# A change to a kernel

A Trainium2 kernel in raw Bass. Each change is traced through the code before it is run; then its result is given, and at the end why.

## The inputs

From the reference program:

~~~python
kernel_name = 'mk_decoder_postln_d1_seqx_r4_7f59ad'
~~~

The reference program's inputs, by name, type and shape:

~~~text
x: float32 [1, 2048, 256]
ctx_1024: float32 [1, 1601, 256]
itok_BxS_8_8191: int32 [1, 2048]
itok_BxS2_1_8191: int32 [1, 1601]
mask_BxSxS2_if1: int32 [1, 2048, 1601]
L0_attn_W_in: float32 [1024, 256]
L0_attn_conv_w: float32 [512, 4]
L0_attn_conv_b: float32 [512]
L0_attn_W_x: float32 [48, 512]
L0_attn_W_dt: float32 [512, 16]
L0_attn_dt_bias: float32 [512]
L0_attn_A_log: float32 [512, 16]
L0_attn_D_skip: float32 [512]
L0_attn_W_out: float32 [256, 512]
L0_xattn_W_q: float32 [256, 256]
L0_xattn_W_k: float32 [256, 256]
L0_xattn_W_v: float32 [256, 256]
L0_xattn_W_o: float32 [256, 256]
L0_ffn_wf: float32 [256, 256]
L0_ffn_uf: float32 [256, 256]
L0_ffn_bf: float32 [256]
L0_ffn_wi: float32 [256, 256]
L0_ffn_ui: float32 [256, 256]
L0_ffn_bi: float32 [256]
L0_ffn_wc: float32 [256, 256]
L0_ffn_uc: float32 [256, 256]
L0_ffn_bc: float32 [256]
L0_ffn_wo: float32 [256, 256]
L0_ffn_uo: float32 [256, 256]
L0_ffn_bo: float32 [256]
L0_ffn_in_c: float32 [256]
~~~

## The kernel

This version passes the check below. Parts that the changes do not touch are left out, as marked.

~~~python
import concourse.bass as bass
from concourse import mybir
from contextlib import ExitStack
F32 = mybir.dt.float32
BF16 = mybir.dt.bfloat16
I32 = mybir.dt.int32
ALU = mybir.AluOpType
ACT = mybir.ActivationFunctionType
AX = mybir.AxisListType
P = 128
L = 2048
D = 256
# ... lines 13 to 15 left out
TAPS = 4
S2 = 1601
H = 16
HD = D // H
CH = 512
NC = L // CH
LT = CH // P
DB = DI // P
DK = D // P
KT = (S2 + P - 1) // P
KLAST = S2 - (KT - 1) * P
HG = 4
G = H // HG
# ... lines 29 to 36 left out
MSTEP = 400
MASKED = 2.0 ** 100
def wait_alone(eng, sem, value, passed):
    eng.wait_ge(sem, value)
    eng.sem_inc(passed, 1)
def keys_values(nc, io, keep, inputs, delta, scratch):
    with ExitStack() as ctx:
        sb = lambda n, s, t=F32: ctx.enter_context(nc.sbuf_tensor(n, s, t))
        sem = lambda n: ctx.enter_context(nc.semaphore(n))
        ps = [ctx.enter_context(nc.psum_tensor(f"kv_ps{i}", [P, 512], F32)) for i in range(8)]
        flat = delta[:].rearrange("p d n -> p (d n)")
# ... lines 48 to 57 left out
        loaded, pos_loaded = sem("kv_loaded"), sem("pos_loaded")
        ctx_loaded = [sem(f"context{n}_loaded") for n in range(4)]
        k_done, v_done, k1_done, r_done, k2_done, k3_done = (sem(n) for n in (
            "k_done", "v_done", "k1_done", "krest_done", "k2_done", "k3_done"))
        v_out, v1_set, bias_step, stored = sem("v_out"), sem("v1_set"), sem("bias_step"), sem("kv_stored")
# ... lines 63 to 65 left out
        with nc.Block() as block:
            @block.sync
            def _(sp):
                sp.dma_start(wk[:], io["WkT"].rearrange("(k p) n -> p k n", p=P)).then_inc(loaded, 16)
                sp.dma_start(pos[:], io["kpos"].broadcast_to([H, S2])).then_inc(pos_loaded, 16)
# ... lines 71 to 75 left out
                sp.dma_start(keep["ident"][:], io["ident"]).then_inc(pos_loaded, 16)
# ... lines 77 to 82 left out
                sp.dma_start(scratch["kbd"].rearrange("j h n -> h j n"), kbpart[:]).then_inc(stored, 16)
# ... lines 84 to 86 left out
            def _(pool):
                pool.memset(V1[:, :, :, HD:], 0.0).then_inc(v1_set, 1)
                pool.wait_ge(v1_set, 1)
                pool.memset(V1[:, :, :, HD:HD + 1], 1.0).then_inc(v1_set, 1)
            @block.tensor
            def _(pe):
                pe.wait_ge(loaded, 32)
                for u, (m, n) in enumerate(units):
                    lo, w = cuts[n]
# ... lines 96 to 100 left out
                for t in range(KT):
                    rows = P if t < KT - 1 else KLAST
                    if t < 8:
                        pe.wait_ge(r_done, t + 1)
# ... lines 105 to 110 left out
            def second(act, u):
                m, n = units[u]
                lo, w = cuts[n]
                act.wait_ge(r_done, u + 1)
                act.copy(kpart[:, m, 1, lo:lo + w], krest[:, m, lo:lo + w]).then_inc(k2_done, 1)
            @block.scalar
            def _(act):
                for u, (m, n) in enumerate(units):
                    lo, w = cuts[n]
                    act.wait_ge(k_done, u + 1)
                    act.copy(kpart[:, m, 0, lo:lo + w], ps[u][:, 0:w]).then_inc(k1_done, 1)
# ... lines 122 to 124 left out
                for t in range(KT):
                    rows = P if t < KT - 1 else KLAST
                    act.wait_ge(v_done, t + 1)
                    act.copy(V1[0:rows, t, :, 0:HD],
                             ps[t % 8][0:rows, 0:D].rearrange("p (h e) -> p h e", h=H)).then_inc(v_out, 1)
            @block.vector
            def _(dve):
# ... lines 132 to 134 left out
                dve.tensor_reduce(pmax[:], kb[:], AX.X, ALU.max).then_inc(bias_step, 1)
# ... lines 136 to 145 left out
                for u, (m, n) in enumerate(units):
                    lo, w = cuts[n]
                    dve.wait_ge(k1_done, u + 1)
                    dve.tensor_tensor(krest[:, m, lo:lo + w], ps[u][:, 0:w], kpart[:, m, 0, lo:lo + w],
                                      ALU.subtract).then_inc(r_done, 1)
                for u, (m, n) in enumerate(units):
                    lo, w = cuts[n]
                    dve.wait_ge(k2_done, u + 1)
                    dve.tensor_tensor(kpart[:, m, 2, lo:lo + w], krest[:, m, lo:lo + w],
                                      kpart[:, m, 1, lo:lo + w], ALU.subtract).then_inc(k3_done, 1)
def input_buffers(nc, ctx, duT):
    sb = lambda n, s: ctx.enter_context(nc.sbuf_tensor(n, s, F32))
# ... lines 158 to 163 left out
    buffers["loaded"] = ctx.enter_context(nc.semaphore("in_weights"))
    buffers["x_loaded"] = [ctx.enter_context(nc.semaphore(n)) for n in ("xT_even", "xT_odd")]
# ... lines 166 to 181 left out
def ssm_inputs(nc, io, keep, inputs, ssm, scratch):
    with ExitStack() as ctx:
        sb = lambda n, s, t=F32: ctx.enter_context(nc.sbuf_tensor(n, s, t))
        sem = lambda n: ctx.enter_context(nc.semaphore(n))
        ps = [ctx.enter_context(nc.psum_tensor(f"in_ps{i}", [P, 512], F32)) for i in range(8)]
# ... lines 187 to 192 left out
        gate = keep["y"][:, 2 * DB:4 * DB, :].rearrange("p (a d) n -> p a d n", a=2)
# ... lines 194 to 198 left out
        st = [sem("u_gate_stored_even"), sem("u_gate_stored_odd")]
# ... lines 200 to 202 left out
        s = {n: sem(n) for n in names}
        delta, duT, bc, A = ssm["delta"], ssm["duT"], ssm["bc"], ssm["A"]
        NU = 2 * DB
        halves = (slice(0, DB // 2), slice(DB // 2, DB))
        def tok(c):
            return slice(c * CH, (c + 1) * CH)
        with nc.Block() as block:
            @block.sync
            def _(sp):
# ... lines 212 to 215 left out
                for c in range(NC):
# ... lines 217 to 219 left out
                    sp.dma_start(scratch["ud"][c], u[:, c % 2]).then_inc(st[c % 2], 16)
                    sp.wait_ge(s["inproj_out"], NU * (c + 1))
                    sp.dma_start(scratch["gd"][c], gate[:, c % 2]).then_inc(st[c % 2], 16)
# ... lines 223 to 225 left out
            def _(pe):
                ring = [0]
                def bank():
# ... lines 229 to 232 left out
                    return ps[6 + r % 2]
                def inproj(c, half):
                    pe.wait_ge(xl[c % 2], 16 * (c // 2 + 1))
                    for m in range(half * DB, (half + 1) * DB):
# ... lines 237 to 239 left out
                        for k in range(DK):
                            mm = pe.matmul(ps[j % 4][:], w_in[:, k, m * P:(m + 1) * P], xT[:, c % 2, k, :],
                                           start=(k == 0), stop=(k == DK - 1))
                        mm.then_inc(s["inproj_done"], 1)
                def transpose_du(c):
                    pe.wait_ge(s["du_done"], 2 * (c + 1))
                    for t in range(LT):
                        b = bank()
                        for d in range(DB):
                            mm = pe.transpose(b[:, d * P:(d + 1) * P], du[:, d, t * P:(t + 1) * P], keep["ident"][:])
# ... lines 250 to 253 left out
                for c in range(NC):
# ... lines 255 to 259 left out
                    for k in range(DB):
                        mm = pe.matmul(ps[4][0:R + 2 * NS, :], w_x[:, k, :], u[:, c % 2, k, :],
# ... lines 262 to 267 left out
                    for t in range(LT):
                        mm = pe.transpose(ps[5][:, t * n:(t + 1) * n], xdbc[:, t * P:(t + 1) * P],
                                          keep["ident"][0:n, 0:n])
# ... lines 271 to 281 left out
            def _(act):
                ring = [0]
                def bank():
# ... lines 285 to 287 left out
                    return ps[6 + r % 2]
                def proj_out(c):
                    for m in range(DB):
# ... lines 291 to 295 left out
                        act.copy(proj[:, c % 2, m, HALO:], ps[j % 4][:]).then_inc(s["inproj_out"], 1)
                def gate_out(c):
                    for m in range(DB):
# ... lines 299 to 302 left out
                        act.activation(gate[:, c % 2, m, :], ps[j % 4][:], ACT.Silu).then_inc(s["inproj_out"], 1)
# ... lines 304 to 311 left out
                for c in range(NC):
# ... lines 313 to 323 left out
                    act.copy(xdbc[:], ps[4][0:R + 2 * NS, :]).then_inc(s["xdbc_out"], 1)
# ... lines 325 to 352 left out
            def _(dve):
# ... lines 354 to 356 left out
                def convolve(c):
# ... lines 358 to 360 left out
                    for k in reversed(range(TAPS)):
                        for m in range(DB):
                            step = TAPS * DB * c + DB * (TAPS - 1 - k) + m
                            src = proj[:, c % 2, m, k:k + CH]
                            if k == TAPS - 1:
                                dve.wait_ge(s["inproj_out"], NU * c + m + 1)
                                dve.tensor_scalar(conv[:, m, :], src, cw[:, m, k:k + 1], cb[:, m:m + 1],
                                                  ALU.mult, ALU.add).then_inc(s["conv_step"], 1)
                            else:
                                dve.wait_ge(s["conv_step"], step - DB + 1)
                                dve.scalar_tensor_tensor(conv[:, m, :], src, cw[:, m, k:k + 1], conv[:, m, :],
                                                         ALU.mult, ALU.add).then_inc(s["conv_step"], 1)
                convolve(0)
                for c in range(NC):
# ... lines 375 to 377 left out
                    dve.tensor_copy(bc[:, LT * c:LT * (c + 1), :],
                                    ps[5][:, 0:LT * (R + 2 * NS)].rearrange("p (t n) -> p t n", t=LT)).then_inc(
                        s["bc_out"], 1)
                    for i, half in enumerate(halves):
# ... lines 382 to 384 left out
                        dve.tensor_scalar(onep[:, half], small[:, half], 1.0, None, ALU.add).then_inc(
                            s["one_plus"], 1)
                        dve.wait_ge(s["one_plus"], 2 * c + i + 1)
                        dve.scalar_tensor_tensor(small[:, half], onep[:, half], -1.0, small[:, half], ALU.add,
                                                 ALU.subtract).then_inc(s["lost"], 1)
                    for i, half in enumerate(halves):
# ... lines 391 to 394 left out
                        dve.tensor_tensor(delta[:, half, tok(c)], delta[:, half, tok(c)], onep[:, half],
                                          ALU.add).then_inc(s["delta_step"], 1)
# ... lines 397 to 401 left out
def ssm_scan(nc, io, keep, ssm, early, scratch):
    with ExitStack() as ctx:
        sb = lambda n, s, t=F32: ctx.enter_context(nc.sbuf_tensor(n, s, t))
        sem = lambda n: ctx.enter_context(nc.semaphore(n))
        bps = [ctx.enter_context(nc.psum_tensor(f"b_ps{i}", [P, CH], F32)) for i in range(DB)]
        hps = [ctx.enter_context(nc.psum_tensor(f"h_ps{i}", [P, DI], F32)) for i in range(LT)]
# ... lines 408 to 410 left out
        MH = (S2 + 1) // 2
        MT = 2 * (L // P)
# ... lines 413 to 415 left out
        delta, duT, bc, A, y = ssm["delta"], ssm["duT"], ssm["bc"], ssm["A"], keep["y"]
        passed, bT_set, dA_set, b_in, scan_done, h_in, y_step, y_zero = (sem(n) for n in (
            "units_started", "bT_set", "dA_set", "b_in", "scan_done", "h_in", "y_step", "y_zero"))
        m_ld = [sem("mask_even"), sem("mask_odd")]
        m_st = [sem("masked_stored_even"), sem("masked_stored_odd")]
        m_is, m_add, m_cnt = sem("mask_zeros"), sem("mask_added"), sem("mask_counted")
# ... lines 422 to 428 left out
        with nc.Block() as block:
            def part(t, array):
                lo, hi = t % 2 * MH, min(S2, (t % 2 + 1) * MH)
                return array[t // 2 * P:(t // 2 + 1) * P, lo:hi], hi - lo
            def store(sp, t):
                sp.wait_ge(m_is, t + 1)
                tile, width = part(t, scratch["md"])
                sp.dma_start(tile, mz[:, t % 2, 0:width]).then_inc(m_st[t % 2], 16)
            @block.sync
            def _(sp):
                for t in range(MT):
# ... lines 440 to 445 left out
                    if t == 2:
                        load_early(nc, sp, io, scratch, early)
# ... lines 448 to 451 left out
            def _(pool):
                pool.memset(macc[:], 0.0).then_inc(m_add, 1)
                for t in range(MT):
# ... lines 455 to 463 left out
                    pool.tensor_tensor(macc[:, 0:width], macc[:, 0:width], mz[:, t % 2, 0:width],
                                       ALU.add).then_inc(m_add, 1)
# ... lines 466 to 480 left out
            def _(pe):
                def transpose_b(n, c):
                    first = isinstance(n, int) and n == 0 and c == 0
                    pe.wait_ge(bT_set, after(n, c, 4))
                    for d in range(DB):
                        if not first:
                            pe.wait_ge(scan_done, after(n, c, d - 3))
                        for t in range(LT):
                            mm = pe.transpose(bps[d][:, t * P:(t + 1) * P], bT[:, c % 2, t, d * P:(d + 1) * P],
                                              keep["ident"][:])
                        mm.then_inc(b_in, 1)
                def transpose_h(n, c):
                    first = isinstance(n, int) and n == 0 and c == 0
                    pe.wait_ge(scan_done, after(n, c, 4))
                    for t in range(LT):
                        if not first:
                            pe.wait_ge(y_step, after(n, c, t - 3))
                        for d in range(DB):
                            mm = pe.transpose(hps[t][:, d * P:(d + 1) * P], h[:, c % 2, d, t * P:(t + 1) * P],
                                              keep["ident"][:])
# ... lines 501 to 511 left out
            def _(dve):
                dve.memset(y[:], 0.0).then_inc(y_zero, 1)
                dve.wait_ge(y_zero, 1)
                def add_up(n, c, t):
                    dve.wait_ge(h_in, after(n, c, t + 1))
                    dve.scalar_tensor_tensor(y[:, LT * c + t, :], hps[t][:], bc[:, LT * c + t, bass.ds(n + CN, 1)],
                                             y[:, LT * c + t, :], ALU.mult, ALU.add).then_inc(y_step, 1)
                def scan(n, c, d):
# ... lines 520 to 526 left out
                    dve.tensor_tensor_scan(h[:, c % 2, d, :], dA[:, c % 2, d, :], bps[d][:], start,
                                           ALU.mult, ALU.add).then_inc(scan_done, 1)
# ... lines 529 to 547 left out
                dve.tensor_reduce(keep["zeros"][:], macc[:], AX.X, ALU.add).then_inc(m_cnt, 1)
class Norm:
    def __init__(self, nc, ctx, name):
        sb = lambda n, s: ctx.enter_context(nc.sbuf_tensor(name + n, s, F32))
# ... lines 552 to 554 left out
        self.step = ctx.enter_context(nc.semaphore(name + "_step"))
        self.root = ctx.enter_context(nc.semaphore(name + "_root"))
        self.steps = 2 * LT + 2
    def vector(self, dve, c, r, out, ready, inc):
        base = self.steps * c
        dve.wait_ge(*ready)
        for t in range(LT):
            dve.bn_stats(self.stats[:, t, :], r(t)).then_inc(self.step, 1)
        for t in range(LT):
            dve.wait_ge(self.step, base + t + 1)
            dve.bn_aggr(self.mv[:, t, :], self.stats[:, t, :]).then_inc(self.step, 1)
        dve.wait_ge(self.step, base + 2 * LT)
        dve.tensor_scalar(self.std[:], self.mv[:, :, 1], EPS, None, ALU.add).then_inc(self.step, 1)
        dve.wait_ge(self.root, c + 1)
        dve.reciprocal(self.std[:], self.std[:]).then_inc(self.step, 1)
        dve.wait_ge(self.step, base + 2 * LT + 2)
# ... lines 571 to 573 left out
    def scalar(self, act, c):
        act.wait_ge(self.step, self.steps * c + 2 * LT + 1)
        act.activation(self.std[:], self.std[:], ACT.Sqrt).then_inc(self.root, 1)
def early_buffers(nc, ctx):
    b = {n: ctx.enter_context(nc.sbuf_tensor(n, shape, F32)) for n, shape in (
        ("w_out", [P, DB, D]), ("wq", [P, DK, D]), ("dskip", [P, DB]), ("u", [P, DB, CH]), ("gate", [P, DB, CH]))}
    b["weights_loaded"] = ctx.enter_context(nc.semaphore("out_weights"))
    b["ug_loaded"] = [ctx.enter_context(nc.semaphore(n)) for n in ("ug_even", "ug_odd")]
    return b
def load_early(nc, sp, io, scratch, b):
    wl = b["weights_loaded"]
    sp.dma_start(b["w_out"][:], io["WoutT"].rearrange("(k p) n -> p k n", p=P)).then_inc(wl, 16)
# ... lines 586 to 588 left out
    sp.dma_start(b["u"][:], scratch["ud"][0]).then_inc(b["ug_loaded"][0], 16)
    sp.dma_start(b["gate"][:], scratch["gd"][0]).then_inc(b["ug_loaded"][0], 16)
def load_keys(eng, io, keep, scratch, g):
    Kg, k_ld = keep["Kg"][g], keep["keys_loaded"][g]
    for j, part in enumerate(KPART):
        src = scratch["kd"][part, g * HG * HD:(g + 1) * HG * HD, :]
        eng.dma_start(Kg[j * HD:(j + 1) * HD], src.rearrange("(h e) n -> e h n", h=HG)).then_inc(k_ld, 16)
    eng.dma_start(Kg[ONES0:ROWS_A], scratch["kbd"][:, g * HG:(g + 1) * HG, :]).then_inc(k_ld, 16)
    eng.dma_start(Kg[ROWS_A:ROWS_B], io["ones"]).then_inc(k_ld, 16)
def ssm_output(nc, io, keep, early, scratch):
    with ExitStack() as ctx:
        sb = lambda n, s, t=F32: ctx.enter_context(nc.sbuf_tensor(n, s, t))
        sem = lambda n: ctx.enter_context(nc.semaphore(n))
        ps = [ctx.enter_context(nc.psum_tensor(f"out_ps{i}", [P, 512], F32)) for i in range(8)]
        w_out, wq, dskip, wl, ld = (early[n] for n in ("w_out", "wq", "dskip", "weights_loaded", "ug_loaded"))
        x = sb("x_res", [P, 2, LT, D])
        u = [early["u"], sb("u_odd", [P, DB, CH])]
        gate = [early["gate"], sb("gate_odd", [P, DB, CH])]
        yg = sb("yg", [P, 2, DB, CH])
        r1 = sb("r1", [P, 2, LT, D])
        x1 = sb("x1", [P, 2, LT, D])
# ... lines 610 to 614 left out
        st = [sem("x1q_even"), sem("x1q_odd")]
        norm = Norm(nc, ctx, "n1")
        names = ("yT_done", "skip_done", "yg_done", "proj_done", "r_done", "x1_done", "x1T_in", "x1T_done", "q_in",
                 "q_out", "q1_done", "qrest_done", "q2_done", "q3_done", "flag_in", "flag_set", "ones_set")
        s = {n: sem(n) for n in names}
        y = keep["y"]
        with nc.Block() as block:
            @block.gpsimd
            def _(pool):
                for v in ld:
                    pool.wait_ge(v, 48 * (NC // 2))
                for g in range(2):
                    load_keys(pool, io, keep, scratch, g)
            @block.sync
            def _(sp):
                def load(c):
                    if c >= 2:
                        sp.wait_ge(s["yg_done"], c - 1)
                        sp.wait_ge(s["r_done"], 2 * (c - 1))
                    if c:
                        sp.dma_start(u[c % 2][:], scratch["ud"][c]).then_inc(ld[c % 2], 16)
                        sp.dma_start(gate[c % 2][:], scratch["gd"][c]).then_inc(ld[c % 2], 16)
                    sp.dma_start(x[:, c % 2], io["x"][c * CH:(c + 1) * CH, :].rearrange(
                        "(t p) n -> p t n", p=P)).then_inc(ld[c % 2], 16)
                def store_q(c):
                    sp.wait_ge(s["q3_done"], DK * (c + 1))
                    for m in range(DK):
                        sp.dma_start(scratch["qd"][:, m * P:(m + 1) * P, c * CH:(c + 1) * CH].rearrange(
# ... lines 643 to 645 left out
                for c in range(NC):
# ... lines 647 to 649 left out
                    sp.dma_start(scratch["x1d"][c * CH:(c + 1) * CH, :].rearrange("(t p) n -> p t n", p=P),
# ... lines 651 to 658 left out
            def _(pe):
                def transpose_y(c):
                    for d in range(DB):
                        if c:
                            pe.wait_ge(s["skip_done"], DB * (c - 1) + d + 1)
                        for t in range(LT):
                            mm = pe.transpose(ps[d][:, t * P:(t + 1) * P], y[:, LT * c + t, d * P:(d + 1) * P],
                                              keep["ident"][:])
                        mm.then_inc(s["yT_done"], 1)
                pe.wait_ge(s["ones_set"], 1)
                pe.matmul(ps[7][0:1, 0:1], keep["zeros"][:], ones[:], start=True, stop=True).then_inc(s["flag_in"], 1)
                pe.wait_ge(wl, 48)
                def out_proj(c):
                    pe.wait_ge(s["yg_done"], c + 1)
                    for t in range(LT):
                        if c and t % 2 == 0:
                            pe.wait_ge(s["r_done"], 2 * (c - 1) + t // 2 + 1)
                        for k in range(DB):
                            mm = pe.matmul(ps[4 + t // 2][:, (t % 2) * D:(t % 2 + 1) * D],
                                           yg[:, c % 2, k, t * P:(t + 1) * P], w_out[:, k, :],
                                           start=(k == 0), stop=(k == DB - 1))
                        mm.then_inc(s["proj_done"], 1)
                def q_proj(c):
# ... lines 682 to 686 left out
                    for k in range(DK):
                        for t in range(LT):
                            mm = pe.transpose(ps[6 + k][:, t * P:(t + 1) * P], x1[:, c % 2, t, k * P:(k + 1) * P],
                                              keep["ident"][:])
                        mm.then_inc(s["x1T_in"], 1)
                    pe.wait_ge(s["x1T_done"], DK * (c + 1))
                    for m in range(DK):
                        for k in range(DK):
                            mm = pe.matmul(ps[6 + m][:], wq[:, k, m * P:(m + 1) * P], x1T[:, k, :],
# ... lines 696 to 707 left out
            def _(act):
                def first_part(c):
                    for k in range(DK):
# ... lines 711 to 713 left out
                        act.copy(x1T[:, k, :], ps[6 + k][:]).then_inc(s["x1T_done"], 1)
                    for m in range(DK):
# ... lines 716 to 720 left out
                        act.mul(qs[:, m, :], ps[6 + m][:], float(HD) ** -0.5).then_inc(s["q_out"], 1)
# ... lines 722 to 734 left out
            def _(dve):
                dve.memset(ones[:], 1.0).then_inc(s["ones_set"], 1)
                dve.wait_ge(s["flag_in"], 1)
                dve.tensor_scalar(keep["flag"][:], ps[7][0:1, 0:1], 1.0, None, ALU.min).then_inc(s["flag_set"], 1)
                dve.wait_ge(wl, 48)
                def skip_gate(c):
                    dve.wait_ge(ld[c % 2], 48 * (c // 2 + 1))
                    if c >= 2:
                        dve.wait_ge(s["proj_done"], LT * (c - 1))
                    for d in range(DB):
                        dve.wait_ge(s["yT_done"], DB * c + d + 1)
                        dve.scalar_tensor_tensor(yg[:, c % 2, d, :], u[c % 2][:, d, :], dskip[:, d:d + 1], ps[d][:],
                                                 ALU.mult, ALU.add).then_inc(s["skip_done"], 1)
                    dve.wait_ge(s["skip_done"], DB * (c + 1))
                    dve.tensor_tensor(yg[:, c % 2], yg[:, c % 2], gate[c % 2][:], ALU.mult).then_inc(s["yg_done"], 1)
                def residual(c):
                    if c >= 2:
                        dve.wait_ge(s["x1_done"], LT * (c - 1))
                    for i in range(2):
                        dve.wait_ge(s["proj_done"], LT * c + 2 * (i + 1))
                        dve.tensor_tensor(r1[:, c % 2, 2 * i:2 * i + 2, :],
                                          ps[4 + i][:].rearrange("p (t n) -> p t n", t=2),
                                          x[:, c % 2, 2 * i:2 * i + 2, :], ALU.add).then_inc(s["r_done"], 1)
                def first_norm(c):
# ... lines 759 to 761 left out
                    norm.vector(dve, c, lambda t: r1[:, c % 2, t, :], lambda t: x1[:, c % 2, t, :],
                                (s["r_done"], 2 * (c + 1)), s["x1_done"])
# ... lines 764 to 772 left out
                        dve.tensor_tensor(qpart[:, m, 2, :], qrest[:, m, :], qpart[:, m, 1, :],
                                          ALU.subtract).then_inc(s["q3_done"], 1)
                skip_gate(0)
                residual(0)
                for c in range(NC):
                    if c + 1 < NC:
                        skip_gate(c + 1)
                    first_norm(c)
                    if c:
                        split_q(c - 1)
# ... lines 783 to 789 stand in the diff
        pA = [ctx.enter_context(nc.psum_tensor(f"max_ps{i}", [P, 2, 512], F32)) for i in range(2)]
        pB = [ctx.enter_context(nc.psum_tensor(f"exp_ps{i}", [P, CH], F32)) for i in range(3)]
        pX = ctx.enter_context(nc.psum_tensor("pv_ps", [P, CH], F32))
        Kg, k_ld = keep["Kg"], keep["keys_loaded"]
        Qg = [sb(f"Qg{g}", [ROWS_B, HG, CH], BF16) for g in range(G)]
        PB = 4
        PT = sb("PT", [P, PB, HG, CH])
        NM = HG * LT
        half = sb("half", [P, 2, NM, 2])
# ... lines 799 to 804 left out
        V1 = keep["V1"]
        q_ld = [sem(f"Q{g}_loaded") for g in range(G)]
        m_ld = [sem(f"M{g}_loaded") for g in range(G)]
        names = ("mask_loaded", "q_ones", "a_done", "a_max", "half_step", "mT_done", "mT_read",
                 "m_step", "b_done", "exp_done", "pv_done", "x_out", "neg_loaded",
                 "x_started", "loads_started", "guards_started", "parts_started")
        s = {n: sem(n) for n in names}
        UA = 2 * NM
        UH = UA // 2
        UB = KT * HG
        NB = 3
        TB, TP, TX = 3, PB, 1
        def krows(t):
            return P if t < KT - 1 else KLAST
        with nc.Block() as block:
            def item(qc, g, per):
                return qc * (G * per) + g * per
            @block.sync
            def _(sp):
                def load_q(qc, g):
                    for j, part in enumerate(QPART):
                        src = scratch["qd"][part, g * HG * HD:(g + 1) * HG * HD, bass.ds(qc * CH, CH)]
                        sp.dma_start(Qg[g][j * HD:(j + 1) * HD], src.rearrange("(h e) n -> e h n", h=HG)).then_inc(
                            q_ld[g], 16)
                def load_mask(qc, at):
                    src = scratch["md"][bass.ds(qc * CH, CH), :].rearrange("(t p) n -> p t n", p=P)
# ... lines 831 to 842 left out
                def chunk(qc, last):
# ... lines 844 to 846 left out
                    for g in range(G):
                        if not last and g == 0:
                            sp.wait_ge(s["b_done"], item(qc, g, UB) + 1)
                        if not (last and g == G - 1):
                            load_m(qc + (g + 1) // G, (g + 1) % G)
                        if not last:
                            if g == 0:
                                load_mask(qc + 1, at)
                            wait_alone(sp, s["b_done"], item(qc, g, UB) + UB, s["loads_started"])
                            load_q(qc + 1, g)
# ... lines 857 to 862 stand in the diff
                    pool.wait_ge(q_ld[g], 16 * NPAIR)
                for g in range(2, G):
                    load_keys(pool, io, keep, scratch, g)
                def guard(qc, g):
                    at = item(qc, g, 4)
                    new, all_masked = nmax[:, g % 2, :], allm[:, g % 2, :]
                    wait_alone(pool, s["half_step"], at + 1, s["guards_started"])
                    pool.tensor_scalar(all_masked, new, MASKED / 2, 3e38, ALU.is_gt, ALU.mult).then_inc(
                        s["half_step"], 1)
# ... lines 872 to 874 left out
                    pool.tensor_tensor(new, new, all_masked, ALU.add).then_inc(s["half_step"], 1)
# ... lines 876 to 889 left out
                def items(qc):
                    for g in range(G):
# ... lines 892 to 897 left out
            def _(pe):
                def max_unit(qc, g, a, masked):
# ... lines 900 to 907 left out
                    for j in range(2):
                        lo = MSTEP * (2 * hf + j)
                        out = pA[a % 2][:, j, 0:MW]
                        mm = pe.matmul(out, Qg[g][0:ROWS_A, hh, t * P:(t + 1) * P], Kg[g][0:ROWS_A, hh, lo:lo + MW],
                                       start=True, stop=not masked)
                        if masked:
                            mm = pe.matmul(out, negI[:], MB[:, bass.ds((qc % 2) * LT + t, 1), lo:lo + MW],
                                           start=False, stop=True)
                    mm.then_inc(s["a_done"], 1)
                def max_rows(qc, g, user=None):
# ... lines 918 to 920 left out
                    pe.transpose(pA[0][0:NM, 0, 0:P], nmax[:, g % 2, :], keep["ident"][:]).then_inc(s["mT_done"], 1)
                def exp_unit(qc, g, t, hh, masked):
                    b = t * HG + hh
# ... lines 924 to 926 left out
                    back = NB if i >= NB else {0: 1, 1: 3, 2: 2}[i]
                    pe.wait_ge(s["exp_done"], item(qc, g, UB) + b - back + 1 + TB)
# ... lines 929 to 937 left out
                def values(qc, g, t):
                    pe.wait_ge(s["exp_done"], item(qc, g, UB) + HG * (t + 1) + TB)
                    if t == 0:
                        pe.wait_ge(s["x_out"], item(qc, g, 1) + TX)
                    for hh in range(HG):
                        mm = pe.matmul(pX[2 * HD * hh:2 * HD * (hh + 1), :],
                                       V1[0:krows(t), t, g * HG + hh, :],
# ... lines 945 to 947 left out
                def chunk(qc, last, masked):
                    nc.disable_value_cache = masked
                    for g in range(G):
                        run(qc, g, last, masked)
                    nc.disable_value_cache = False
                def run(qc, g, last, masked):
                    after = [(qc + (g + i) // G, (g + i) % G) for i in (1, 2)]
                    k = 0
                    rows_taken = False
                    until = UA if not last or g < G - 2 else UH if g == G - 2 else 0
                    for t in range(KT):
                        hh = 0
                        for step in "EEMVEMEM":
                            if step == "E":
# ... lines 962 to 966 left out
                            elif step == "M" and k < min(until, (t + 1) * UA // KT):
# ... lines 968 to 972 left out
                            elif step == "V" and t >= 2:
                                values(qc, g, t - 2)
                            elif step == "V" and g > 0:
# ... lines 976 to 979 left out
                    if g == G - 1:
# ... lines 981 to 992 left out
                pe.wait_ge(s["q_ones"], 16 * G)
                zeros = pe.value_load(keep["flag"][0:1, 0:1], min_val=0, max_val=1)
# ... lines 995 to 1008 left out
            def _(act):
                for g in range(G):
                    act.dma_start(Qg[g][ONES0:ROWS_A], io["ones"][:, 0:HG, 0:CH]).then_inc(s["q_ones"], 16)
                act.sem_inc(s["exp_done"], TB)
                def x_from_psum(qc, g):
                    wait_alone(act, s["pv_done"], item(qc, g, KT) + KT + TP, s["x_started"])
                    act.copy(X[:, g, bass.ds(qc * CH, CH)], pX[:]).then_inc(s["x_out"], 1)
                def run(qc, g):
                    for t in range(KT):
                        for hh in range(HG):
                            b = t * HG + hh
# ... lines 1020 to 1026 left out
                    if g == G - 1:
                        x_from_psum(qc, g)
                with act.Fori(0, NC) as qc:
                    for g in range(G):
                        run(qc, g)
            @block.vector
            def _(dve):
                dve.sem_inc(s["x_out"], TX)
                dve.sem_inc(s["pv_done"], TP)
                def maxima(qc, g, lo, hi):
                    for a in range(lo, hi):
# ... lines 1038 to 1042 left out
                def both(qc, g):
# ... lines 1044 to 1046 left out
                    dve.tensor_reduce(nmax[:, g % 2, :], half[:, g % 2], AX.X, ALU.min).then_inc(s["half_step"], 1)
# ... lines 1048 to 1052 left out
                def run(qc, g, last):
                    after = [(qc + (g + i) // G, (g + i) % G) for i in (1, 2)]
                    if last and g == G - 1:
# ... lines 1056 to 1058 left out
                    if last and g == G - 2:
# ... lines 1060 to 1062 left out
                    rows_out(*after[0])
                    maxima(*after[1], 4, UH)
                maxima(0, 0, 0, UA)
                both(0, 0)
                maxima(0, 1, 0, 4)
                rows_out(0, 0)
                maxima(0, 1, 4, UH)
                with dve.Fori(0, NC - 1) as qc:
                    for g in range(G):
# ... lines 1072 to 1084 stand in the diff
        gb = sb("gb", [P, 3, DK])
        bo = sb("bo", [1, D])
# ... lines 1087 to 1093 stand in the diff
        x2T = sb("x2T", [P, DK, CH])
        act_g = {g: sb(f"act_{g}", [P, DK, CH]) for g in gates}
        ig = sb("ig", [P, DK, CH])
        cs = sb("cs", [P, DK, CH])
# ... lines 1098 to 1110 stand in the diff
        NW = 1 + 2 * 4 + 3 + 1
        NG = 3 * DK
        with nc.Block() as block:
            @block.sync
            def _(sp):
                def load(c):
                    if c >= 2:
# ... lines 1118 to 1134 stand in the diff
                    sp.dma_start(w[g][:], io[f"w{g}T"].rearrange("(k p) n -> p k n", p=P)).then_inc(wl, 16)
                    sp.dma_start(uw[g][:], io[f"u{g}T"].rearrange("(k p) n -> p k n", p=P)).then_inc(wl, 16)
                with nc.allow_non_contiguous_dma(reason="256 values once"):
# ... lines 1138 to 1143 stand in the diff
                        load(c + 1)
                    sp.wait_ge(s["res_done"], LT * (c + 1))
                    sp.dma_start(out[c * CH:(c + 1) * CH, :].rearrange("(t p) n -> p t n", p=P),
                                 res[:, c % 2]).then_inc(st[c % 2], 16)
                for v in st:
                    sp.wait_ge(v, 16 * (NC // 2))
            @block.gpsimd
            def _(pool):
                pool.memset(onerow[:], 1.0).then_inc(s["row_set"], 1)
            @block.tensor
            def _(pe):
                def state_bias():
                    pe.wait_ge(wl, 16 * NW)
                    for j, g in enumerate(gates):
                        for m in range(DK):
                            for k in range(DK):
                                mm = pe.matmul(ps[6][:, j * DK + m:j * DK + m + 1], uw[g][:, k, m * P:(m + 1) * P],
# ... lines 1161 to 1171 stand in the diff
                    for t in range(LT):
                        if c and t % 2 == 0:
                            pe.wait_ge(s["r_done"], 2 * (c - 1) + t // 2 + 1)
                        for g in range(G):
                            mm = pe.matmul(ps[2 + t // 2][:, (t % 2) * D:(t % 2 + 1) * D],
                                           on[:, g, t * P:(t + 1) * P], wo[:, g, :], start=(g == 0),
                                           stop=(g == G - 1))
                        mm.then_inc(s["proj_done"], 1)
                def gate_products(c):
                    pe.wait_ge(s["x2_done"], LT * (c + 1))
                    if c:
                        pe.wait_ge(s["h_done"], 2 * c)
                    for k in range(DK):
                        for t in range(LT):
                            mm = pe.transpose(ps[4 + k][:, t * P:(t + 1) * P], x2[:, c % 2, t, k * P:(k + 1) * P],
                                              keep["ident"][:])
                        mm.then_inc(s["x2T_in"], 1)
                    pe.wait_ge(s["x2T_done"], DK * (c + 1))
                    for j, g in enumerate(gates):
                        for m in range(DK):
# ... lines 1192 to 1194 left out
                            elif r == 0:
                                pe.wait_ge(s["gb_set"], 1)
                            for k in range(DK):
                                mm = pe.matmul(ps[6 + r % 2][:], w[g][:, k, m * P:(m + 1) * P], x2T[:, k, :],
                                               start=(k == 0), stop=(k == DK - 1))
                            mm.then_inc(s["gate_in"], 1)
                def h_products(c):
                    for t in range(LT):
                        o = ps[4 + t // 2][:, (t % 2) * D:(t % 2 + 1) * D]
                        for k in range(DK):
                            pe.matmul(o, x2T[:, k, t * P:(t + 1) * P], w["o"][:, k, :], start=(k == 0), stop=False)
                        if t == 0:
                            pe.wait_ge(s["c_done"], c + 1)
                        for k in range(DK):
                            pe.matmul(o, cs[:, k, t * P:(t + 1) * P], uw["o"][:, k, :], start=False, stop=False)
# ... lines 1210 to 1216 stand in the diff
                state_bias()
                for c in range(NC):
                    gate_products(c)
                    if c + 1 < NC:
                        out_proj(c + 1)
                    h_products(c)
                    if c + 2 < NC:
                        sums(c + 2)
            @block.scalar
            def _(act):
                norm2.scalar(act, 0)
                for c in range(NC):
                    for k in range(DK):
# ... lines 1230 to 1232 left out
                        act.copy(x2T[:, k, :], ps[4 + k][:]).then_inc(s["x2T_done"], 1)
# ... lines 1234 to 1236 left out
                    else:
                        act.wait_ge(s["gb_set"], 1)
                    for j, g in enumerate(gates):
                        for m in range(DK):
                            r = NG * c + DK * j + m
                            act.wait_ge(s["gate_in"], r + 1)
                            act.activation(act_g[g][:, m, :], ps[6 + r % 2][:], ACT.Tanh if g == "c" else ACT.Sigmoid,
                                           bias=gb[:, j, m:m + 1]).then_inc(s["gate_done"], 1)
                    if c + 1 < NC:
                        norm2.scalar(act, c + 1)
                    for i in range(2):
                        act.wait_ge(s["h_in"], LT * c + 2 * (i + 1))
                        if c:
                            act.wait_ge(s["res_done"], LT * c)
                        act.activation(hh[:, 2 * i:2 * i + 2, :], ps[4 + i][:].rearrange("p (t n) -> p t n", t=2),
                                       ACT.Tanh).then_inc(s["h_done"], 1)
# ... lines 1253 to 1264 stand in the diff
                        j = G * c + g
                        dve.wait_ge(s["sum_done"], j + 1)
                        dve.tensor_tensor(on[:, g, :], X[:, g, c * CH:(c + 1) * CH], ps[j % 2][:],
                                          ALU.mult).then_inc(s["on_done"], 1)
                def second_norm(c):
                    dve.wait_ge(ld[c % 2], 16 * (c // 2 + 1))
                    if c:
                        dve.wait_ge(s["x2_done"], LT * c)
                    for i in range(2):
                        dve.wait_ge(s["proj_done"], LT * c + 2 * (i + 1))
                        dve.tensor_tensor(r2[:, 2 * i:2 * i + 2, :],
                                          ps[2 + i][:].rearrange("p (t n) -> p t n", t=2),
                                          x1[:, c % 2, 2 * i:2 * i + 2, :], ALU.add).then_inc(s["r_done"], 1)
                    if c >= 2:
                        dve.wait_ge(s["r3_done"], c - 1)
                    norm2.vector(dve, c, lambda t: r2[:, t, :], lambda t: x2[:, c % 2, t, :],
                                 (s["r_done"], 2 * (c + 1)), s["x2_done"])
                def cell(c):
# ... lines 1283 to 1287 left out
                    for m in range(DK):
                        last = dve.scalar_tensor_tensor(cs[:, m, :], act_g["f"][:, m, :], c0[:, m:m + 1], ig[:, m, :],
                                                        ALU.mult, ALU.add)
                    last.then_inc(s["c_done"], 1)
                def third_norm(c):
                    dve.wait_ge(s["h_done"], 2 * (c + 1))
                    dve.tensor_tensor(hh[:], hh[:], x2[:, c % 2], ALU.add).then_inc(s["r3_done"], 1)
# ... lines 1295 to 1302 left out
                dve.wait_ge(s["gb_in"], 1)
                dve.tensor_tensor(gb[:], gb[:], ps[6][:, 0:NG].rearrange("p (j m) -> p j m", j=3),
                                  ALU.add).then_inc(s["gb_set"], 1)
# ... lines 1306 to 1312 left out
def program(nc, io, out):
    scratch = {}
    for name, shape, t in (("kd", [3, D, S2], BF16), ("kbd", [3, H, S2], BF16), ("qd", [3, D, L], BF16),
                           ("md", [L, S2], BF16), ("ud", [NC, P, DB, CH], F32), ("gd", [NC, P, DB, CH], F32),
                           ("x1d", [L, D], F32)):
        scratch[name] = nc.dram_tensor("scratch_" + name, shape, t, kind="Internal").ap()
    with ExitStack() as ctx:
        keep = {
            "ident": ctx.enter_context(nc.sbuf_tensor("ident", [P, P], F32)),
            "V1": ctx.enter_context(nc.sbuf_tensor("V1", [P, KT, H, 2 * HD], F32)),
            "zeros": ctx.enter_context(nc.sbuf_tensor("zeros", [P, 1], F32)),
            "flag": ctx.enter_context(nc.sbuf_tensor("flag", [1, 1], I32)),
        }
        y = ctx.enter_context(nc.sbuf_tensor("y_or_X", [P, L // P, DI], F32))
        X = y[:].rearrange("p t n -> p (t n)").rearrange("p (g n) -> p g n", g=G)
        keep["y"] = y
        early = early_buffers(nc, ctx)
        with ExitStack() as ssm_ctx:
            ssm = {n: ssm_ctx.enter_context(nc.sbuf_tensor(n, shape, F32)) for n, shape in (
                ("delta", [P, DB, L]), ("duT", [P, L // P, DI]), ("bc", [P, L // P, R + 2 * NS]),
                ("A", [P, DB, NS]))}
            with ExitStack() as in_ctx:
                inputs = input_buffers(nc, in_ctx, ssm["duT"])
                keys_values(nc, io, keep, inputs, ssm["delta"], scratch)
                ssm_inputs(nc, io, keep, inputs, ssm, scratch)
            ssm_scan(nc, io, keep, ssm, early, scratch)
        with ExitStack() as key_ctx:
# ... lines 1340 to 1347 stand in the diff
    import concourse.bacc as bacc
    from concourse.bass_utils import run_bass_kernel_spmd as launch
    g = {k: np.asarray(v) for k, v in inputs.items()}
    wo_rows = np.zeros((G, P, D), np.float32)
    woT = g["L0_xattn_W_o"].T
    for h in range(H):
        wo_rows[h // HG, 2 * HD * (h % HG):2 * HD * (h % HG) + HD] = woT[h * HD:(h + 1) * HD]
    sel = np.zeros((P, P), np.float32)
    for h in range(HG):
        sel[2 * HD * h + HD, 2 * HD * h:2 * HD * h + HD] = 1.0
    ratio = 2.0 ** (-8.0 / H)
    arrays = {
# ... lines 1360 to 1364 left out
        "WqT": g["L0_xattn_W_q"].T, "WkT": g["L0_xattn_W_k"].T, "WvT": g["L0_xattn_W_v"].T, "WoP": wo_rows,
        "bo": g["L0_ffn_bo"][None], "in_c": g["L0_ffn_in_c"],
        "ident": np.eye(P, dtype=np.float32), "sel": sel,
        "negI": (-MASKED * np.eye(P, dtype=np.float32)).astype(ml_dtypes.bfloat16),
        "ones": np.ones((3, HG, S2), ml_dtypes.bfloat16),
        "slopes": np.array([[ratio ** i] for i in range(1, H + 1)], np.float32),
# ... lines 1371 to 1378 left out
    io = {k: nc.dram_tensor("in_" + k, v.shape, mybir.dt.from_np(v.dtype), kind="ExternalInput").ap()
          for k, v in arrays.items()}
    out = nc.dram_tensor("out", [L, D], F32, kind="ExternalOutput").ap()
    program(nc, io, out)
    r = launch(nc, [{"in_" + k: v for k, v in arrays.items()}], core_ids=[0])
    return r.results[0]["out"].reshape(1, L, D)
~~~

## The check

Each version is built for the chip and then run in the instruction-level simulator with its race detector on. The run must end, and the outputs must be finite and agree with the reference within bounds. A version can fail by a data race, a semaphore race, a deadlock, NaN or inf, wrong values, a read of memory that it has not written, or a refusal by the build. The simulator fills memory that was never written with NaN and refuses most reads of bytes that still belong to an earlier tile. The race detector takes semaphore waits and drains, with what follows from them, as order. Queue order serves between TensorE's matmuls and transposes, except in the row-tile case below; on another engine it does not order a compute instruction's write after an earlier compute instruction's read, whatever the distance. It also counts as data races, when nothing orders them, two engines on one PSUM bank and 32-partition quadrant, reads included; two matmuls from different row tiles of one tiling mode into one bank and quadrant; and two Pool instructions in which different Q7 cores both read or both write the same 16 partitions, the cores being counted from each operand's start partition. A wait on an engine's compute instruction covers its earlier compute instructions. Most reads of SBUF or PSUM bytes last written under another tensor's name are refused, padding included.

## Change 1, to the kernel above

~~~diff
--- before.py
+++ after.py
@@ -783,7 +783,30 @@
                     if c + 1 < NC:
                         residual(c + 1)
                 split_q(NC - 1)
-def attention(nc, io, keep, scratch, X):
+def tail_buffers(nc, ctx, early):
+    flat = {n: early[n][:].rearrange("p d n -> p (d n)") for n in ("w_out", "u", "gate")}
+    b = {"sel": flat["w_out"][:, 0:P], "wo": flat["u"][:, 0:G * D].rearrange("p (g n) -> p g n", g=G),
+         "den": flat["gate"][0:H, 0:L]}
+    for n in ("out_proj_weights", "sums_gathered", "den_step", "reciprocals_in_place", "last_in_place"):
+        b[n] = ctx.enter_context(nc.semaphore(n))
+    return b
+def move_sums(sp, X, b, c, back):
+    tokens = slice(c * CH, (c + 1) * CH)
+    for h in range(HG):
+        row = 2 * HD * h + HD
+        rows = X[row:row + 1, :, tokens]
+        spread = b["den"][G * h:G * (h + 1), tokens]
+        if back:
+            sp.dma_start(rows, spread).then_inc(b["reciprocals_in_place" if c < NC - 1 else "last_in_place"], 16)
+        else:
+            sp.dma_start(spread, rows).then_inc(b["sums_gathered"], 16)
+def invert(dve, b, lo, hi, step):
+    den = b["den"][:, lo * CH:hi * CH]
+    dve.wait_ge(b["sums_gathered"], 16 * HG * hi)
+    dve.tensor_scalar(den, den, 1.0, None, ALU.add).then_inc(b["den_step"], 1)
+    dve.wait_ge(b["den_step"], step + 1)
+    dve.reciprocal(den, den).then_inc(b["den_step"], 1)
+def attention(nc, io, keep, tail_b, scratch, X):
     with ExitStack() as ctx:
         sb = lambda n, s, t=F32: ctx.enter_context(nc.sbuf_tensor(n, s, t))
         sem = lambda n: ctx.enter_context(nc.semaphore(n))
@@ -857,6 +880,15 @@
                 with sp.Fori(0, NC - 1) as qc:
                     chunk(qc, False)
                 chunk(NC - 1, True)
+                sp.dma_start(tail_b["sel"], io["sel"]).then_inc(tail_b["out_proj_weights"], 16)
+                sp.dma_start(tail_b["wo"], io["WoP"].rearrange("g p n -> p g n")).then_inc(
+                    tail_b["out_proj_weights"], 16)
+                sp.wait_ge(s["x_out"], G * (NC - 1) + TX)
+                for c in range(NC - 1):
+                    move_sums(sp, X, tail_b, c, back=False)
+                sp.wait_ge(tail_b["den_step"], 2)
+                for c in range(NC - 1):
+                    move_sums(sp, X, tail_b, c, back=True)
             @block.gpsimd
             def _(pool):
                 for g in range(2):
@@ -1072,13 +1104,13 @@
                         run(qc, g, False)
                 for g in range(G):
                     run(NC - 1, g, True)
-def tail(nc, io, keep, scratch, X, out):
+                invert(dve, tail_b, 0, NC - 1, 0)
+def tail(nc, io, keep, tail_b, scratch, X, out):
     with ExitStack() as ctx:
         sb = lambda n, s, t=F32: ctx.enter_context(nc.sbuf_tensor(n, s, t))
         sem = lambda n: ctx.enter_context(nc.semaphore(n))
         ps = [ctx.enter_context(nc.psum_tensor(f"t_ps{i}", [P, 512], F32)) for i in range(8)]
-        sel = sb("sel", [P, P])
-        wo = sb("wo", [P, G, D])
+        sel, wo, wl_o, rec_ld = (tail_b[n] for n in ("sel", "wo", "out_proj_weights", "reciprocals_in_place"))
         gates = ("f", "i", "c")
         w = {g: sb(f"ffn_w{g}", [P, DK, D]) for g in (*gates, "o")}
         uw = {g: sb(f"ffn_u{g}", [P, DK, D]) for g in (*gates, "o")}
@@ -1087,7 +1119,6 @@
         onerow = sb("onerow", [1, P])
         c0 = sb("c0", [P, DK])
         x1 = sb("x1r", [P, 2, LT, D])
-        den = sb("den", [P, L * H // P])
         on = sb("on", [P, G, CH])
         r2 = sb("r2", [P, LT, D])
         x2 = sb("x2", [P, 2, LT, D])
@@ -1098,13 +1129,10 @@
         hh = sb("hh", [P, LT, D])
         res = sb("res", [P, 2, LT, D])
         wl = sem("gate_weights")
-        wl_o = sem("out_proj_weights")
-        den_ld = sem("sums_gathered")
-        rec_ld = sem("reciprocals_in_place")
         ld = [sem("x1_even"), sem("x1_odd")]
         st = [sem("out_even"), sem("out_odd")]
         norm2, norm3 = Norm(nc, ctx, "n2"), Norm(nc, ctx, "n3")
-        names = ("row_set", "gb_in", "gb_set", "sum_done", "den_done", "on_done", "proj_done", "r_done", "x2_done",
+        names = ("row_set", "gb_in", "gb_set", "sum_done", "on_done", "proj_done", "r_done", "x2_done",
                  "x2T_in", "x2T_done", "gate_in", "gate_done", "ig_done", "c_done", "h_in", "h_done", "r3_done",
                  "res_done")
         s = {n: sem("t_" + n) for n in names}
@@ -1118,17 +1146,7 @@
                         sp.wait_ge(s["r_done"], 2 * (c - 1))
                     sp.dma_start(x1[:, c % 2], scratch["x1d"][c * CH:(c + 1) * CH, :].rearrange(
                         "(t p) n -> p t n", p=P)).then_inc(ld[c % 2], 16)
-                for h in range(HG):
-                    row = 2 * HD * h + HD
-                    sp.dma_start(den[P // HG * h:P // HG * (h + 1), :], X[row:row + 1, :, :].rearrange(
-                        "o g (b n) -> o (g b) n", n=L * H // P)).then_inc(den_ld, 16)
-                sp.dma_start(sel[:], io["sel"]).then_inc(wl_o, 16)
-                sp.dma_start(wo[:], io["WoP"].rearrange("g p n -> p g n")).then_inc(wl_o, 16)
-                sp.wait_ge(s["den_done"], 2)
-                for h in range(HG):
-                    row = 2 * HD * h + HD
-                    sp.dma_start(X[row:row + 1, :, :].rearrange("o g (b n) -> o (g b) n", n=L * H // P),
-                                 den[P // HG * h:P // HG * (h + 1), :]).then_inc(rec_ld, 16)
+                move_sums(sp, X, tail_b, NC - 1, back=False)
                 load(0)
                 sp.dma_start(bo[:], io["bo"]).then_inc(wl, 16)
                 for g in (*gates, "o"):
@@ -1138,6 +1156,8 @@
                     for j, g in enumerate(gates):
                         sp.dma_start(gb[:, j, :], io[f"b{g}"].rearrange("(k p) -> p k", p=P)).then_inc(wl, 16)
                     sp.dma_start(c0[:], io["in_c"].rearrange("(k p) -> p k", p=P)).then_inc(wl, 16)
+                sp.wait_ge(tail_b["den_step"], 4)
+                move_sums(sp, X, tail_b, NC - 1, back=True)
                 load(1)
                 for c in range(NC):
                     if c >= 1 and c + 1 < NC:
@@ -1161,11 +1181,15 @@
                                                c0[:, k:k + 1], start=(k == 0), stop=(k == DK - 1))
                     mm.then_inc(s["gb_in"], 1)
                 def sums(c):
+                    if c < NC - 1:
+                        pe.wait_ge(rec_ld, 16 * HG * (NC - 1))
+                    else:
+                        pe.wait_ge(tail_b["last_in_place"], 16 * HG)
                     for g in range(G):
                         j = G * c + g
                         if j >= 2:
                             pe.wait_ge(s["on_done"], j - 1)
-                        pe.matmul(ps[j % 2][:], sel[:], X[:, g, c * CH:(c + 1) * CH], start=True,
+                        pe.matmul(ps[j % 2][:], sel, X[:, g, c * CH:(c + 1) * CH], start=True,
                                   stop=True).then_inc(s["sum_done"], 1)
                 def out_proj(c):
                     pe.wait_ge(s["on_done"], G * (c + 1))
@@ -1210,7 +1234,6 @@
                         pe.matmul(o, onerow[:], bo[:], start=False, stop=True).then_inc(s["h_in"], 1)
                 pe.wait_ge(s["row_set"], 1)
                 pe.wait_ge(wl_o, 32)
-                pe.wait_ge(rec_ld, 16 * HG)
                 sums(0)
                 out_proj(0)
                 sums(1)
@@ -1253,12 +1276,12 @@
                 norm3.scalar(act, NC - 1)
             @block.vector
             def _(dve):
-                dve.wait_ge(den_ld, 16 * HG)
-                dve.tensor_scalar(den[:], den[:], 1.0, None, ALU.add).then_inc(s["den_done"], 1)
-                dve.wait_ge(s["den_done"], 1)
-                dve.reciprocal(den[:], den[:]).then_inc(s["den_done"], 1)
+                invert(dve, tail_b, NC - 1, NC, 2)
                 def divide(c):
-                    dve.wait_ge(rec_ld, 16 * HG)
+                    if c < NC - 1:
+                        dve.wait_ge(rec_ld, 16 * HG * (NC - 1))
+                    else:
+                        dve.wait_ge(tail_b["last_in_place"], 16 * HG)
                     if c:
                         dve.wait_ge(s["proj_done"], LT * c)
                     for g in range(G):
@@ -1340,8 +1363,9 @@
             keep["Kg"] = [key_ctx.enter_context(nc.sbuf_tensor(f"Kg{g}", [ROWS_B, HG, S2], BF16)) for g in range(G)]
             keep["keys_loaded"] = [key_ctx.enter_context(nc.semaphore(f"K{g}_loaded")) for g in range(G)]
             ssm_output(nc, io, keep, early, scratch)
-            attention(nc, io, keep, scratch, X)
-        tail(nc, io, keep, scratch, X, out)
+            tail_b = tail_buffers(nc, ctx, early)
+            attention(nc, io, keep, tail_b, scratch, X)
+        tail(nc, io, keep, tail_b, scratch, X, out)
 def kernel(**inputs):
     import numpy as np
     import ml_dtypes
~~~

### Trace

1. Inventory, in diff order.
 - New `tail_buffers`: views `sel` on `w_out`, `wo` on `u`, `den` on `gate`, plus five semaphores in the outer `ctx`.
 - New `move_sums`: four DMAs per chunk between X rows and `den`, either direction.
 - New `invert`: one wait, then add 1, a second wait, and reciprocal in place.
 - `attention`, sync: loads `sel` and `wo`, waits on `x_out`, gathers chunks 0 to 2, waits `den_step` 2, writes them back.
 - `attention`, vector: `invert(dve, tail_b, 0, NC - 1, 0)` at the end.
 - `tail`: local `sel`, `wo`, `den` and their semaphores go; `den_done` leaves the names.
 - `tail`, sync: gather of chunk 3 first, write-back after the weight loads.
 - `tail`, PE: waits move into `sums`; `rec_ld` wait before it removed. Vector: `invert(..., NC - 1, NC, 2)`, waits in `divide` by chunk.
 - `program`: creates `tail_b` between `ssm_output` and `attention`.

2. Shapes. CH = 512, NC = 4, H = 16, HD = 16, HG = G = 4. The line with DI is left out, but X is `[P, L//P, DI]` regrouped to G = 4 and indexed by 2048 tokens, so 16*DI/4 = 2048 and DI = 512, DB = 4. `w_out` flat holds 1024 floats per partition and `sel` takes 128. `u` flat holds 2048 and `wo` takes 4*256 = 1024. `gate` flat holds 2048 and `den` takes partitions 0 to 15, all 2048 columns. Every view fits.

3. Does the head mapping survive? For h = 0 the row is 16 and the spread is den[0:4]; for h = 3 the row is 112 and the spread is den[12:16]. Source `X[row:row+1, :, tokens]` is 1 x 4 x 512, destination 4 x 512; g runs over partitions 4h to 4h+3. The write-back uses the same pair reversed, and the arithmetic is elementwise, so each value returns to its own place. All 16 partitions of a chunk are covered before `invert` reads them.

4. Are these DMA operands legal? On the X side dim 0 is one partition and the later steps, 2048 and 1 elements, stay inside that partition's 8192-float row. The Trainium skill's DMA rules forbid later dims that step whole partitions; here only dim 0 of `den` steps partitions. Runs are 2 KiB and contiguous. The leading unit dim against a two-dim side also stood in the removed lines, `[1, 32, 256]` against `[32, 256]`, so the builder takes that form.

5. Who still uses `w_out`, `u` and `gate`? In `ssm_output`, PE reads `w_out`, DVE reads `u[0]` and `gate[0]` for c = 0 and 2, and sync refills them at c = 2. Each DVE read waits `ld[c % 2]`, so the refill has landed. The new writes come in the next block. Block ends must order engines, since `u_odd`, `yg` and `r1` are freed there and their space is taken again. Pool's `load_keys` DMAs write only `Kg`. The buffers belong to the outer `ctx`, so nothing frees them early, and reads come under the name that the DMA wrote.

6. Is X complete for chunks 0 to 2 when the gather starts? DVE gives `x_out` TX = 1, and ACT one per item. `sp.wait_ge(s["x_out"], G * (NC - 1) + TX)` waits 13. Could 13 ACT increments meet it without DVE's? PE's first `values` waits `x_out` at item 0 + TX = 1 before the first product, and ACT's first copy waits on `pv_done`; DVE's increment therefore precedes all of ACT's. Value 13 means items 0 to 11, that is chunks 0 to 2. ACT's later copies write columns 1536 to 2047 only, so gathers and write-backs share no byte with them.

7. Counts in `attention`. Gathers: 3 * 4 * 16 = 192. `invert` waits 16 * 4 * 3 = 192, the full total, so no partial count from DMAs in flight is relied on. The add raises `den_step` to 1, the reciprocal waits 0 + 1, then raises it to 2. Sync waits 2 and issues 12 write-backs, 192 on `reciprocals_in_place`. The same-engine read after write has its semaphore wait. The write-back over X rows follows the gather's read through `sums_gathered`, DVE and `den_step`.

8. Can this circle? DVE reaches `invert` after its last `run`; nothing printed on PE or ACT needs DVE after that. Sync reaches its wait after `chunk(NC - 1, True)`, with all loads issued. ACT's twelfth copy needs neither. No cycle closes.

9. Chunk 3 in `tail`. Four gathers bring `sums_gathered` to 256; `invert` waits 16 * 4 * 4 = 256. Might they have met the wait of 192 earlier? They are issued in the next block, after DVE passed that wait. `den_step`: the add makes 3, the wait is 2 + 1, the reciprocal makes 4, sync waits 4. Columns are 1536 to 2047, whereas write-backs possibly still in flight read columns 0 to 1535 of `den`. They write X columns 0 to 1535 while the new gather reads from 1536 on.

10. Removed waits. Before, one `rec_ld` wait covered every read of X. Now `sums(0)` to `sums(2)` wait 192, and `sums(3)` waits 64 on `last_in_place`, which four DMAs fill. `divide` has the same split on DVE. The separate semaphore keeps chunk 3's increments out of the 192 total. `pe.wait_ge(wl_o, 32)` still covers both weight DMAs, two times 16.

11. Does sync's new wait in `tail` block a producer? It stands after bo, eight matrices, three biases and c0: 13 DMAs, matching NW = 13, so `state_bias` is not held. `load(0)` is ahead of it too. `load(1)` follows it, and it needs only DVE's first two instructions. PE reaches `sums(3)` in the trip c = 1 of its loop, by which time DVE has no dependence left on that wait.

12. Semaphores and space. The five semaphores enter the outer `ctx` while `key_ctx` is open, so they outlive `K{g}_loaded`; release is not last-in first-out for semaphores. No SBUF tensor is taken in that position, so memory nesting is unchanged. Whether semaphore numbers could mind this order the Trainium skill does not say; no printed line shows a refusal. SBUF use only shrinks in `tail`. `sel` and `wo` are now APs and are sliced as APs; no `sel[:]` remains.

13. Engine rules. `invert` works on fp32 SBUF from partition 0, one tensor input, in place over the same elements, so two-port splitting does no harm. Sel's matmul keeps 128 partitions and one bank of output; `ps[j % 2]` is guarded by `on_done` as before. Values are the same as in the former kernel, with the add and reciprocal applied once per chunk.

14. Weighing. No step left a fault open. The riskiest new access is the gather and write-back of X rows while ACT still copies chunk 3; the wait of `x_out` at 13 and the disjoint columns close it. Remaining doubt lies in the left-out lines of `attention` and the semaphore nesting. The forecast is that the version will pass.

Verdict before the run: it passes the check (chance of passing: 87 in 100).

### Result

The version passed the check.

## Why change 1 passed

A near version failed with a semaphore race:

~~~text
SemaphoreRace: SP (I-29024) increments semaphore 186:reciprocals_in_place from 192 to 208 and is not ordered after PE (I-29051)'s wait for it >= 192, which can be met by SP (I-3168) (incremented it to 16), SP (I-3169) (incremented it to 32), SP (I-3170) (incremented it to 48), SP (I-3171) (incremented it to 64), SP (I-3172) (incremented it to 80), SP (I-3173) (incremented it to 96), SP (I-3174) (incremented it to 112), SP (I-3175) (incremented it to 128), SP (I-3176) (incremented it to 144), SP (I-3177) (incremented it to 160), SP (I-3178) (incremented it to 176), SP (I-3179) (incremented it to 192) and also by SP (I-3169) (incremented it to 32), SP (I-3170) (incremented it to 48), SP (I-317 [cut]
~~~

From that version to this one:

~~~diff
--- before.py
+++ after.py
@@ -788,5 +788,5 @@
     b = {"sel": flat["w_out"][:, 0:P], "wo": flat["u"][:, 0:G * D].rearrange("p (g n) -> p g n", g=G),
          "den": flat["gate"][0:H, 0:L]}
-    for n in ("out_proj_weights", "sums_gathered", "den_step", "reciprocals_in_place"):
+    for n in ("out_proj_weights", "sums_gathered", "den_step", "reciprocals_in_place", "last_in_place"):
         b[n] = ctx.enter_context(nc.semaphore(n))
     return b
@@ -798,5 +798,5 @@
         spread = b["den"][G * h:G * (h + 1), tokens]
         if back:
-            sp.dma_start(rows, spread).then_inc(b["reciprocals_in_place"], 16)
+            sp.dma_start(rows, spread).then_inc(b["reciprocals_in_place" if c < NC - 1 else "last_in_place"], 16)
         else:
             sp.dma_start(spread, rows).then_inc(b["sums_gathered"], 16)
@@ -1182,5 +1182,8 @@
                     mm.then_inc(s["gb_in"], 1)
                 def sums(c):
-                    pe.wait_ge(rec_ld, 16 * HG * (NC - 1 if c < NC - 1 else NC))
+                    if c < NC - 1:
+                        pe.wait_ge(rec_ld, 16 * HG * (NC - 1))
+                    else:
+                        pe.wait_ge(tail_b["last_in_place"], 16 * HG)
                     for g in range(G):
                         j = G * c + g
@@ -1276,5 +1279,8 @@
                 invert(dve, tail_b, NC - 1, NC, 2)
                 def divide(c):
-                    dve.wait_ge(rec_ld, 16 * HG * (NC - 1 if c < NC - 1 else NC))
+                    if c < NC - 1:
+                        dve.wait_ge(rec_ld, 16 * HG * (NC - 1))
+                    else:
+                        dve.wait_ge(tail_b["last_in_place"], 16 * HG)
                     if c:
                         dve.wait_ge(s["proj_done"], LT * c)
~~~

The easiest place to break was the count that releases the read of X in the tail. The attention block issues 3 * 4 = 12 write-backs, and the tail issues 4 more. In the near version all 16 raised `reciprocals_in_place`, while PE's early `sums` waited for `16 * HG * (NC - 1)` = 192. The message names that pair. SP (I-29024) takes the semaphore from 192 to 208 and is not ordered after PE (I-29051)'s wait, which I-3168 to I-3179, twelve DMAs, can meet, or another set of increments.

The rule comes from the message and the check. The Trainium skill's page "DMA: Bandwidth & Descriptors" gives the reason: early engine completions of a later DMA can fill the count for an earlier one.

Here `"reciprocals_in_place" if c < NC - 1 else "last_in_place"` splits the two groups. The first semaphore ends at 192 and the second at 64, and each wait asks for its whole total.

`sums_gathered` still has a wait at 192 and then grows to 256. It is safe because SP passes `sp.wait_ge(tail_b["den_step"], 2)` before the last four gathers, and DVE raises `den_step` only after its wait for 192.

The trace in hindsight. The forecast was right. Step 10 decided it: the separate semaphore keeps chunk 3's increments out of the 192 total, and each wait is for a full count. Step 10 is false in "one `rec_ld` wait covered every read of X": the removed lines show one on PE and another in DVE's `divide`, run at each call. Step 9 closed the matching question on `sums_gathered` by the block boundary and DVE having passed its wait; SP's wait for `den_step` 2 also orders it in the printed code. Step 5 inferred ordering at block ends, step 8 spoke only for printed lines, and step 12 left the nesting of semaphores open. The pass settles these for the build and the simulator; the chip was not run.

To carry over. When DMAs on one semaphore are split into an early and a late group, check that each wait for the early total, or the completion of the early DMAs that it counts, is ordered before the late group is issued, or that the late group has its own semaphore.
